# A change to a kernel

A Trainium2 kernel in raw Bass for eight cores. Each change is traced through the code before it is run; then its result is given, and at the end why.

## The inputs

From the reference program:

~~~python
kernel_name = 'mk_sandwich_d1_jaxref_1024_a1d1f6'
def setup_inputs(seed: int = 0):
    np.random.seed(seed)
    _w = jnp.asarray
    def _L0_attn_setup():
        import math
        import jax, jax.numpy as jnp
        import numpy as np
        B, T, E, H, L = (2, 2048, 1024, 16, 1024)
        key = jax.random.key(seed)
        ks = jax.random.split(key, 11)
        w = lambda k, shape: jax.random.normal(k, shape, jnp.float32) * 0.02
        return {'x': jax.random.normal(ks[0], (B, T, E), jnp.float32), 'Wq': w(ks[1], (E, E)), 'bq': jnp.zeros((E,), jnp.float32), 'Wk': w(ks[2], (E, E)), 'bk': jnp.zeros((E,), jnp.float32), 'Wv': w(ks[3], (E, E)), 'bv': jnp.zeros((E,), jnp.float32), 'Wl': w(ks[4], (E, L)), 'bl': jnp.zeros((L,), jnp.float32), 'Wo': w(ks[5], (L, E)), 'bo': jnp.zeros((E,), jnp.float32)}
    _L0_attn_in = _L0_attn_setup()
    def _L0_ffn_setup():
        import jax, jax.numpy as jnp
        import numpy as np
        B, S, D = (8, 4096, 1024)
        E, R, K = (6, 16, 2)
        key = jax.random.key(seed)
        ks = jax.random.split(key, 9)
        sc = 0.02
        return {'x': jax.random.normal(ks[0], (B, S, D), jnp.float32), 'base_W': jax.random.normal(ks[1], (D, D), jnp.float32) * sc, 'base_b': jax.random.normal(ks[2], (D,), jnp.float32) * sc, 'shared_A': jax.random.normal(ks[3], (R, D), jnp.float32) * sc, 'shared_B': jax.random.normal(ks[4], (D, R), jnp.float32) * sc, 'routed_A': jax.random.normal(ks[5], (E, R, D), jnp.float32) * sc, 'routed_B': jax.random.normal(ks[6], (E, D, R), jnp.float32) * sc, 'router_W': jax.random.normal(ks[7], (E, D), jnp.float32) * sc, 'router_b': jax.random.normal(ks[8], (E,), jnp.float32) * sc}
    _L0_ffn_in = _L0_ffn_setup()
    _d = {
        "L0_attn_x": _L0_attn_in["x"],
        "L0_attn_Wq": _L0_attn_in["Wq"],
        "L0_attn_bq": _L0_attn_in["bq"],
        "L0_attn_Wk": _L0_attn_in["Wk"],
        "L0_attn_bk": _L0_attn_in["bk"],
        "L0_attn_Wv": _L0_attn_in["Wv"],
        "L0_attn_bv": _L0_attn_in["bv"],
        "L0_attn_Wl": _L0_attn_in["Wl"],
        "L0_attn_bl": _L0_attn_in["bl"],
        "L0_attn_Wo": _L0_attn_in["Wo"],
        "L0_attn_bo": _L0_attn_in["bo"],
        "L0_ffn_base_W": _L0_ffn_in["base_W"],
        "L0_ffn_base_b": _L0_ffn_in["base_b"],
        "L0_ffn_shared_A": _L0_ffn_in["shared_A"],
        "L0_ffn_shared_B": _L0_ffn_in["shared_B"],
        "L0_ffn_routed_A": _L0_ffn_in["routed_A"],
        "L0_ffn_routed_B": _L0_ffn_in["routed_B"],
        "L0_ffn_router_W": _L0_ffn_in["router_W"],
        "L0_ffn_router_b": _L0_ffn_in["router_b"],
    }
    _x0 = _d["L0_attn_x"]
    _d["L0_attn_x"] = jax.random.normal(jax.random.fold_in(jax.random.key(seed), 1), (16, 2048, 1024), dtype=_x0.dtype)
    del _x0
    return _d
~~~

## The kernel

This version passes the check below. Parts that the changes do not touch are left out, as marked.

~~~python
import numpy as np
import ml_dtypes
from contextlib import ExitStack
import concourse.bass as bass
import concourse.mybir as mybir
from concourse.bass_utils import run_bass_kernel_spmd
F32 = mybir.dt.float32
BF16 = mybir.dt.bfloat16
U32 = mybir.dt.uint32
AF = mybir.ActivationFunctionType
ALU = mybir.AluOpType
NSEQ = 2
T = 2048
D = 1024
NCH = 8
SLT = 512
# ... lines 17 to 20 left out
NT = NSEQ * 16
NSTEP = NSEQ * 8 * 8 * 8
NM = NSTEP // 2
NU = 120
PARTS = {"q": 8, "k": 8, "v0": 8, "v1": 8, "fv": 8, "bo": 8, "z": 8, "y": 9, "h": 1,
# ... lines 26 to 35 left out
def score_end(seq, tq, j):
    return 8 * ((j * 8 + tq) if seq == 0 else (64 + tq * 8 + j)) + 8
class Plan:
# ... lines 39 to 46 left out
        self.due, self.mark = {}, {}
# ... lines 48 to 51 left out
        self.kqn, self.kqslot, self.kqcount = 0, {}, [0] * 4
        self.von, self.voslot, self.vocount = 0, {}, [0] * 4
# ... lines 54 to 58 left out
        self.filler = []
# ... lines 60 to 76 left out
    def later(self, dm, st):
        if self.tail:
            self.emit(st)
        else:
            self.due.setdefault(self.m + dm, []).append(st)
    def tick(self):
        for st in self.due.pop(self.m, []):
            self.emit(st)
    def past(self, name, dm):
        return lambda: self.tail or name in self.mark and self.m >= self.mark[name] + dm
# ... lines 87 to 95 left out
    def emit(self, st):
        kind = st[0]
        if kind in PARTS:
# ... lines 99 to 107 left out
        elif kind == "ln":
            n = len(self.ln_no)
            self.ln_no[st[1:]] = n
            xs = n % (4 if self.front else 2)
            self.xn_slot[st[1:]] = xs
            self.xn_wait[st[1:]] = self.xn_free[xs]
# ... lines 114 to 116 left out
        elif kind == "ln3":
            self.mark["x", st[1]] = self.m
            self.rstd("x", st[1])
        elif kind == "ga":
            self.mark["ga", st[1]] = self.m
            self.gates += 4
        elif kind == "gb":
            self.mark["gb", st[1]] = self.m
# ... lines 125 to 130 stand in the diff
            u = st[1]
            self.u_done.setdefault(u % 8, []).append(self.m)
        self.steps.append(st)
    def group_end(self, key):
        kind = key[0]
        if kind in ("ti", "fv", "v0") or kind == "k" and key[1] == 0:
# ... lines 137 to 144 stand in the diff
                self.k_direct.setdefault(mo, []).append(key)
            else:
                self.kq_slot(key)
# ... lines 148 to 181 left out
    def kq_slot(self, key):
        s = self.kqn % 4
        self.kqn += 1
        self.kqcount[s] += 1
        self.kqslot[key] = (s, self.kqcount[s])
    def parts(self, *key):
        cost = {"h": 8 * NA / 512.0}.get(key[0], 1.0)
        return [(cost, key + (i,), None) for i in range(PARTS[key[0]])]
    def run(self, pieces):
        for _, st, _ in pieces:
            self.emit(st)
    def add(self, st, cost=0.0, ready=None):
        self.filler.append((cost, st, ready))
    @staticmethod
    def held(group, ready):
        return [(group[0][0], group[0][1], ready)] + group[1:]
    @staticmethod
    def within(group, item, at=4):
# ... lines 200 to 239 left out
        for sl in range(3):
# ... lines 241 to 245 left out
        for sl in range(4):
# ... lines 247 to 249 left out
    def head_pair(self, j):
        out = []
        for sl in range(4):
# ... lines 253 to 260 left out
            else:
                out += self.parts("q", 0, sl, j)
            out += self.parts("v0", sl, j)
        return out
# ... lines 265 to 271 stand in the diff
            if sl == 3:
                qs.append([(0.0, ("late", "bw"), None)])
            qs += [self.parts("v1", sl, tt, jh) for tt in range(4) for jh in range(2)]
# ... lines 275 to 284 left out
        filler = self.filler
        self.need = {}
# ... lines 287 to 295 left out
        self.need[1] = len(filler)
        cost0 = lambda: sum(c for c, _, _ in filler)
        whole = cost0() + 6 * 96 + sum(c for b in ones for c, _, _ in b)
# ... lines 299 to 304 stand in the diff
                filler += ones.pop(0)
        self.n_in = len(filler)
        self.total0 = cost0()
    def u_ready(self, n):
        if n >= NT - 2:
            return ("ul", n) in self.mark and self.m >= self.mark["ul", n] + 1
        p = n // 2
        return p in self.u_done and len(self.u_done[p]) == (8 if n < 16 else 1) and self.m >= self.u_done[p][-1] + 1
    def build_second_half(self):
# ... lines 314 to 320 stand in the diff
            filler += parts("bo", h)
        add(("tu", 0, 0), 2.0, past(("l", 0), 2))
        def late(n):
            return n == NT - 4
        def t3_of(n):
            return [(2.0, ("t3", n, 0), past(("x", n), 3))]
# ... lines 327 to 338 left out
        for n in range(NT - 2):
# ... lines 340 to 348 left out
            elif late(n + 1):
                self.at_late = len(filler)
                add(("lu", n + 1), 0.0, u_ready(n + 1))
                add(("lu", n + 2), 0.0, u_ready(n + 2))
            z1 = parts("z", n, 1)
            filler += z1[:4] + (t3_of(n - 1) if n > 0 else []) + z1[4:6]
# ... lines 355 to 360 stand in the diff
                filler += y0[:2] + th_of(n - 2) + y0[2:6] + h + y0[6:] + y1[:4] + (tu if late(n + 1) else [])
            else:
                filler += h
                y1 = []
            filler += y1[4:6]
            add(("ln3", n), 0.0, past(("z", n), 3))
# ... lines 367 to 389 left out
    def build_stream(self):
        filler, n_in = self.filler, self.n_in
# ... lines 392 to 394 left out
        n_all = len(filler)
# ... lines 396 to 398 left out
        def rate_of(m):
# ... lines 400 to 402 left out
            if m < NM - 31:
                return min(max(left, 0.0) / (NM - 31.0 - m), 6.0)
            if m < NM - 15:
                return min(max(left + part2, 0.0) / (NM - 15.0 - m), 6.0)
            return 5.5
# ... lines 408 to 414 stand in the diff
                if n_all - len(filler) > n_in:
                    queued += cost
            self.steps.append(("qk", 2 * m))
# ... lines 418 to 420 left out
            while filler and credit > 0 and (filler[0][2] is None or filler[0][2]()):
                cost, st, _ = filler.pop(0)
# ... lines 423 to 434 left out
    def values(self, g):
        u, s, end, seq, tq, j, half = where(g)
# ... lines 437 to 439 left out
        if seq == 0:
            self.later(1, ("ust", u))
            if tq == 7:
                self.whole_pairs.add(j)
                self.steps.append(("kv", j, tuple(self.k_store.get(j, [])), tuple(self.v_store.get(j, []))))
        elif j == 7 and half is not None:
            self.mark["ul", NT - 2 + half] = self.m
# ... lines 447 to 454 stand in the diff
        filler, emit, parts = self.filler, self.emit, self.parts
        c, d = NT - 2, NT - 1
        def drain(keep, units=1e9):
            while len(filler) > keep and units > 0:
                cost, st, _ = filler.pop(0)
                emit(st)
# ... lines 461 to 484 left out
def build_nc():
    nc = bass.Bass("TRN2", target_bir_lowering=False, detect_race_conditions=False)
    dx = nc.dram_tensor("x", [NSEQ, T, D], F32, kind="ExternalInput").ap()
    dw = {n: nc.dram_tensor(n, [D, D], F32, kind="ExternalInput").ap()
          for n in ("wq", "wkT", "wvT", "wl", "wo", "bwT")}
    dastk = nc.dram_tensor("astk", [D, NA], F32, kind="ExternalInput").ap()
    dbstk = nc.dram_tensor("bstk", [112, D], F32, kind="ExternalInput").ap()
    dbcols = nc.dram_tensor("bcols", [128, 32], F32, kind="ExternalInput").ap()
    drows = nc.dram_tensor("rows", [2, D], F32, kind="ExternalInput").ap()
# ... lines 494 to 502 stand in the diff
        base = (nc.sbuf_base + 31) // 32 * 32
        ctx.enter_context(nc.sbuf_tensor("slab", [128, 212480], mybir.dt.uint8))
        def place(name, off, shape, dt):
            return nc.alloc_sbuf_tensor_at(name, [128] + shape, dt, offset=base + off)
        wq_sb = place("wq_sb", 0, [NCH, D], BF16)
        wkl_sb = place("wkl_sb", 16384, [NCH, D], BF16)
# ... lines 509 to 514 left out
        xfm = [place("xfm%d" % i, X0 + 8192 * i, [NCH, SLT], BF16) for i in range(4)]
        X1 = 147968
        wl_sb = place("wl_sb", X1, [NCH, D], BF16)
        q0_sb = [place("q0_sb%d" % i, 164352 + 4096 * i, [T], BF16) for i in range(2)]
        p_sb = [place("p_sb%d" % i, 172544 + 2048 * i, [1024], BF16) for i in range(4)]
        xst = [place("xst%d" % i, 180736 + 4096 * i, [D], F32) for i in range(3)]
        xn = [place("xn%d" % i, 193024 + 2048 * i, [D], BF16) for i in range(2)]
        xst += [place("xst%d" % (3 + i), 168448 + 4096 * i, [D], F32) for i in range(3)]
        xn += [place("xn%d" % (2 + i), 197120 + 2048 * i, [D], BF16) for i in range(2)]
# ... lines 524 to 529 stand in the diff
        astk = place("astk_sb", X0 + 24576, [NCH, NA], BF16)
        bstk = place("bstk_sb", X0 + 26464, [D], BF16)
        urow = [place("urow%d" % i, X0 + 28544 + 2048 * i, [D], BF16) for i in range(2)]
        wo_sb = place("wo_sb", 0, [NCH, D], BF16)
        bw_sb = place("bw_sb", 16384, [NCH, D], BF16)
        x2 = [place("x2_%d" % i, 32768 + 4096 * i, [D], F32) for i in range(4)]
# ... lines 536 to 551 left out
        bcols = sm("bcols_sb", [32], F32)
# ... lines 553 to 556 left out
        st = {k: [sm("st%s%d" % (k, i), [14], F32) for i in range(4)] for k in "axzy"}
# ... lines 558 to 576 left out
        def new(name):
            return ctx.enter_context(nc.semaphore(name))
        full = [new("full%d" % i) for i in range(8)]
        empt = [new("empty%d" % i) for i in range(8)]
        def filled(key):
            b, n = P.at[key]
            return full[b], n
        def emptied(key):
            b, n = P.at[key]
            return empt[b], n
        scores, exps, values, norms, recips = (new(n) for n in ("scores", "exps", "values", "norms", "recips"))
        xn0_ok, xn1_ok, xn3_ok, xn3_last = (new(n) for n in ("xn0_ok", "xn1_ok", "xn3_ok", "xn3_last"))
        stat = {k: new("stat_" + k) for k in "axzy"}
        aggr = {k: new("aggr_" + k) for k in "axzy"}
        rstd = new("rstd")
        zapp, zsum, yapp, ysum = (new(n) for n in ("zapp", "zsum", "yapp", "ysum"))
        zapp_l, zsum_l, yapp_l, ysum_l = (new(n) for n in ("zapp_l", "zsum_l", "yapp_l", "ysum_l"))
# ... lines 594 to 604 stand in the diff
        q_us = [new("q_us%d" % i) for i in range(2)]
        q_ur = [new("q_ur%d" % i) for i in range(2)]
        q_y = [new("q_y%d" % i) for i in range(2)]
        FRONT_END = ("fb", "v", 1)
        X0_LAST = ("v0", 3, 7)
        IN1_LAST = ("v1", 3, 3, 1)
        ROW2 = {0: 2, 1: 1}
        def xfm_of(seq, sl):
            return sl if seq == 0 else 4 + sl % 2
# ... lines 614 to 624 left out
        def _(t):
# ... lines 626 to 631 left out
            def one(key, i, n, cols, lhs, rhs):
                r = t.matmul(ps(key)[:, 0:cols], lhs, rhs, start=(i == 0), stop=(i == n - 1))
                if i == n - 1:
                    r.then_inc(full[P.at[key][0]], 1)
# ... lines 636 to 641 left out
            for step in P.steps:
                kind, key = step[0], step[:-1]
                if kind == "qk":
                    g = step[1]
                    u, s, _, seq, tq, j, half = where(g)
# ... lines 647 to 652 left out
                    if seq == 0 and tq == 0 and s % 2 == 0:
                        t.wait_ge(*emptied(("k", 0, s // 2, j)))
                    if seq == 0 and tq % 2 == 0 and s == 0:
                        t.wait_ge(*emptied(("q", 0, tq // 2, j)))
                    if seq == 1 and tq == 0 and s == 0:
                        if j in P.k_store:
# ... lines 659 to 666 stand in the diff
                        t.wait_ge(empt[2 * slot], P.front_fills[2 * slot])
                        t.wait_ge(empt[2 * slot + 1], P.front_fills[2 * slot + 1])
                    for ci in range(n):
# ... lines 670 to 675 left out
                    r.then_inc(scores, 1)
                elif kind == "pv":
                    g = step[1]
                    u, s, end, seq, tq, j, half = where(g)
# ... lines 680 to 682 left out
                    if seq == 0 and tq == 0 and s % 2 == 0:
                        t.wait_ge(*emptied(("v0", s // 2, j)))
                    if seq == 1 and tq == 0 and s == 0:
                        if j in P.v_store:
                            t.wait_ge(q_vl[j], 16 * len(v_quads(P.v_store[j])))
                        for kk in P.v_direct.get(j, [])[-2:]:
                            t.wait_ge(*emptied(kk))
# ... lines 690 to 727 left out
                elif kind == "fv":
# ... lines 729 to 734 left out
                    one(key, k, NCH, 512, wvT_sb[:, k, i * 128:(i + 1) * 128], wl_sb[:, k, h * 512:(h + 1) * 512])
                elif kind == "ti":
                    _, seq, tt, _ = step
                    t.wait_ge(*xn_done(seq, tt))
                    wait_bank(key)
                    transposes(key, xn[P.xn_slot[seq, tt]])
# ... lines 741 to 749 stand in the diff
                        wait_bank(key)
                    one(key, k, NCH, SLT, wkl_sb[:, k, mo * 128:(mo + 1) * 128], xfm[xfm_of(seq, sl)][:, k, :])
# ... lines 752 to 766 stand in the diff
                        if sl == 0 and j == 0:
                            for ii in range(NCH):
                                t.wait_ge(*emptied(("fv", ii, 1)))
# ... lines 770 to 800 left out
                elif kind == "z":
                    _, n, h, k = step
                    if k == 0:
                        if h == 0:
                            t.wait_ge(*emptied(("tu", n)))
# ... lines 806 to 815 left out
                elif kind == "h":
                    n = step[1]
                    t.wait_ge(*emptied(("t3", n)))
# ... lines 819 to 828 left out
                elif kind == "y":
                    _, n, h, k = step
                    if k == 0:
                        if h == 0:
                            t.wait_ge(*emptied(("t3", n)))
# ... lines 834 to 836 left out
                    if k == NCH and h == 0:
                        t.wait_ge(*emptied(("th", n)))
# ... lines 839 to 843 left out
        def _(v):
# ... lines 845 to 850 left out
            def leave(key, out, in_):
                v.wait_ge(*filled(key))
                v.tensor_copy(out, in_).then_inc(empt[P.at[key][0]], 1)
            def biased(key, out, col, scale):
                v.wait_ge(*filled(key))
                v.tensor_scalar(out, ps(key), col, scale, ALU.add, ALU.mult).then_inc(empt[P.at[key][0]], 1)
            def stats(kind, n, half, src):
                r = v.bn_stats(st[kind][n % 4][:, 6 * half:6 * half + 6], src)
                if half == 1:
                    r.then_inc(stat[kind], 1)
                    v.wait_ge(stat[kind], n + 1)
                    v.bn_aggr(st[kind][n % 4][:, 12:14], st[kind][n % 4][:, 0:12]).then_inc(aggr[kind], 1)
            v.wait_ge(q_const, 48)
            for step in P.steps:
                kind, key = step[0], step[:-1]
                last = kind in PARTS and step[-1] == PARTS[kind] - 1
                if kind == "pv":
                    g = step[1]
                    u, s, end, seq, tq, j, half = where(g)
# ... lines 870 to 878 left out
                    if seq == 0:
                        o = u0[u % 4][:]
                        if u >= 4:
                            v.wait_ge(q_u0[u % 4], 16 * (u // 4))
                    else:
# ... lines 884 to 887 left out
                        if u == 64:
                            v.wait_ge(*filled(X0_LAST))
# ... lines 890 to 899 left out
                elif kind == "fb":
                    _, n, h, _ = step
                    o = (0 if n == "k" else 8) + 4 * h
                    v.wait_ge(*filled(key))
                    v.tensor_tensor(bklc[:, o:o + 4], ps(key)[:, 0:4], bcols[:, 24 + 4 * h:28 + 4 * h],
                                    ALU.add).then_inc(empt[P.at[key][0]], 1)
# ... lines 906 to 908 left out
                elif kind == "ln":
                    _, seq, tt = step
                    slot, count, _ = P.xslot[seq, tt]
# ... lines 912 to 915 left out
                    v.wait_ge(q_x[slot], 16 * count)
                    stats("a", n, 0, xst[slot][:, 0:512])
                    stats("a", n, 1, xst[slot][:, 512:1024])
                elif kind == "ti" and P.ev[key] == "V":
# ... lines 920 to 925 stand in the diff
                    _, _, sl, mo, _ = step
                    if sl == 0 and mo == 0:
                        v.wait_ge(*emptied(("fb", "k", 1)))
                    biased(key, k_sb[:, mo, sl * SLT:(sl + 1) * SLT], bklc[:, mo:mo + 1], 1.0)
                elif kind == "k" and last and step[1] == 1:
                    _, _, sl, mo, _ = step
                    if key in P.kqslot:
                        s, count = P.kqslot[key]
                        if count > 1:
                            v.wait_ge(q_kq[s], 16 * (count - 1))
                        biased(key, kq[s][:], bklc[:, mo:mo + 1], 1.0)
                    else:
                        v.wait_ge(values, score_end(0, 7, mo))
                        biased(key, k_sb[:, mo, sl * SLT:(sl + 1) * SLT], bklc[:, mo:mo + 1], 1.0)
                elif kind == "q" and last and step[1] == 0:
                    _, _, sl, mo, _ = step
                    if mo == 1 and sl == 0:
                        v.wait_ge(xn0_ok, 16)
# ... lines 944 to 949 stand in the diff
                    if count > 1:
                        v.wait_ge(q_kq[s], 16 * (count - 1))
                    else:
                        v.wait_ge(*filled(P.xn_free[2 + s // 2]))
                    biased(key, kq[s][:], bcols[:, mo:mo + 1], 0.125)
# ... lines 955 to 961 left out
                elif kind == "v1" and last:
# ... lines 963 to 966 left out
                    v.wait_ge(*filled(key))
                    if nd:
                        v.wait_ge(values, score_end(0, 7, jh * 4 + nd - 1))
                        dst = v_sb[:, jh * 4:jh * 4 + nd, tok * 130:(tok + 1) * 130]
                        r = v.tensor_copy(dst.rearrange("p j (h c) -> p j h c", h=2)[:, :, :, 0:64], src[:, 0:nd])
                    if nd < 4:
                        s, count = P.voslot[key]
                        if count > 1:
                            v.wait_ge(q_vo[s], 16 * (count - 1))
# ... lines 976 to 980 left out
                elif kind == "fold_end":
                    for h in range(2):
                        v.wait_ge(*emptied(("fb", "v", h)))
# ... lines 984 to 989 left out
                elif kind == "bo" and last:
# ... lines 991 to 993 left out
                    v.wait_ge(*filled(key))
                    v.tensor_tensor(bo_t[:, h * 512:(h + 1) * 512], ps(key), bo_t[:, h * 512:(h + 1) * 512],
                                    ALU.add).then_inc(empt[P.at[key][0]], 1)
                elif kind == "tu":
                    n = step[1]
                    if n >= 2:
# ... lines 1000 to 1005 stand in the diff
                    if n == 0 and h == 0:
                        for i in range(2):
                            v.wait_ge(*emptied(("bo", i)))
# ... lines 1009 to 1011 left out
                    v.wait_ge(*filled(key))
                    v.tensor_tensor(o, ps(key), bo_t[:, h * 512:(h + 1) * 512],
                                    ALU.add).then_inc(empt[P.at[key][0]], 1)
                    v.wait_ge(*emptied(key))
                    stats("z", n, h, o)
                elif kind == "zadd":
                    i = step[1]
                    slot, count, _ = P.xslot["u", NT - 1]
                    o = x2[(NT - 1) % 4][:, i * 512:(i + 1) * 512]
                    if i == 0:
                        v.wait_ge(q_x[slot], 16 * count)
                    v.wait_ge(zapp_l, i + 1)
                    v.tensor_tensor(o, o, xst[slot][:, i * 512:(i + 1) * 512], ALU.add).then_inc(zsum_l, 1)
# ... lines 1025 to 1031 left out
                elif kind == "t3":
                    n = step[1]
                    if n >= 2:
                        v.wait_ge(*filled(("y", n - 2, 1)))
                    leave(key, x3fm[n % 2][:], psb(key).rearrange("p (c t) -> p c t", c=NCH))
                elif kind == "h":
                    s = step[1] % 2
                    v.wait_ge(*filled(key))
# ... lines 1040 to 1058 left out
                elif kind == "gb":
# ... lines 1060 to 1066 left out
                    if n >= 2:
                        v.wait_ge(*filled(("th", n - 2)))
# ... lines 1069 to 1078 left out
                elif kind == "th":
                    n = step[1]
                    if n >= 2:
                        v.wait_ge(*filled(("y", n - 2, 1)))
                    leave(key, hT[n % 2][0:112, :], psb(key)[0:112, 0:128])
                elif kind == "y" and last:
# ... lines 1085 to 1088 left out
                    v.wait_ge(*filled(key))
                    v.tensor_tensor(o, ps(key), bb_t[:, h * 512:(h + 1) * 512],
                                    ALU.add).then_inc(empt[P.at[key][0]], 1)
                    v.wait_ge(*emptied(key))
                    stats("y", n, h, o)
                elif kind == "yadd":
# ... lines 1095 to 1097 left out
                    v.tensor_tensor(o, o, x2[(NT - 1) % 4][:, i * 512:(i + 1) * 512], ALU.add).then_inc(ysum_l, 1)
        @block.scalar
        def _(a):
            def leave(key, out, in_):
                a.wait_ge(*filled(key))
# ... lines 1103 to 1109 left out
            for step in P.steps:
                kind, key = step[0], step[:-1]
                last = kind in PARTS and step[-1] == PARTS[kind] - 1
                if kind == "qk":
                    g = step[1]
                    a.wait_ge(scores, g + 1)
# ... lines 1116 to 1124 left out
                elif kind == "ln" and step[1] == 0:
                    _, seq, tt = step
                    n, slot = P.ln_no[seq, tt], P.xslot[seq, tt][0]
                    if P.xn_wait[seq, tt]:
                        a.wait_ge(*filled(P.xn_wait[seq, tt]))
# ... lines 1130 to 1136 left out
                elif kind == "k" and last and step[1] == 0 and P.ev[key] == "S":
                    _, _, sl, mo, _ = step
                    a.wait_ge(*emptied(("fb", "k", mo // 4)))
                    a.wait_ge(*filled(key))
# ... lines 1141 to 1149 left out
                elif kind == "ln3" and step[1] == NT - 1:
                    n = NT - 1
                    a.wait_ge(*filled(("t3", n - 2)))
# ... lines 1153 to 1163 left out
        def _(g):
            def rstd_of(kind, n):
                s_, r_, c = st[kind][n % 4], rs[kind][n % 4], 3 * P.rs_no[kind, n]
                g.wait_ge(aggr[kind], n + 1)
                g.tensor_scalar(r_[:, 0:1], s_[:, 13:14], EPS, None, ALU.add).then_inc(rstd, 1)
# ... lines 1169 to 1172 left out
            def apply(kind, n, out, src, done):
                r_ = rs[kind][n % 4]
                g.wait_ge(rstd, 3 * P.rs_no[kind, n])
                g.tensor_scalar(out, src, r_[:, 1:2], r_[:, 2:3], ALU.mult, ALU.add).then_inc(done, 1)
            for k in range(NCH):
                g.dma_start(out=wkT_sb[:, k, :], in_=dw["wkT"][k * 128:(k + 1) * 128, :]).then_inc(q_row[k], 16)
                g.dma_start(out=wl_sb[:, k, 0:512], in_=dw["wl"][k * 128:(k + 1) * 128, 0:512]).then_inc(q_row[k], 16)
            for k in range(NCH):
                g.dma_start(out=wl_sb[:, k, 512:D],
                            in_=dw["wl"][k * 128:(k + 1) * 128, 512:D]).then_inc(q_row[NCH + k], 16)
# ... lines 1183 to 1186 left out
            for h, sem in enumerate((q_wq0, q_wq1)):
# ... lines 1188 to 1193 left out
            for step in P.steps:
                kind, key = step[0], step[:-1]
                last = kind in PARTS and step[-1] == PARTS[kind] - 1
                if kind == "ln":
# ... lines 1198 to 1200 left out
                    if seq == 1:
                        g.wait_ge(*filled(P.xn_wait[seq, tt]))
                        apply("a", n, xn[P.xn_slot[seq, tt]][:], xst[slot][:], xn1_ok)
                elif kind == "fold_end":
                    g.wait_ge(*filled(FRONT_END))
# ... lines 1206 to 1212 stand in the diff
                elif kind == "late":
                    g.wait_ge(*filled(("k", 1, 3, 7)))
                    g.dma_start(out=bw_sb[:], in_=wsrc("bwT")).then_inc(q_bw, 16)
                elif kind == "z" and last and step[2] == 1:
                    n = step[1]
                    slot, count, _ = P.xslot["u", n]
                    rstd_of("z", n)
                    if n < NT - 1:
                        apply("z", n, x2[n % 4][:], x2[n % 4][:], zapp)
                        g.wait_ge(zapp, n + 1)
                        g.wait_ge(q_x[slot], 16 * count)
                        g.tensor_tensor(x2[n % 4][:], x2[n % 4][:], xst[slot][:], ALU.add).then_inc(zsum, 1)
                elif kind == "ln3":
                    n = step[1]
                    rstd_of("x", n)
                    if n < NT - 1:
                        if n >= 2:
                            g.wait_ge(*filled(("t3", n - 2)))
# ... lines 1231 to 1236 left out
                elif kind == "ysum":
# ... lines 1238 to 1241 left out
                    g.tensor_tensor(y_sb[n % 2][:], y_sb[n % 2][:], x2[n % 4][:], ALU.add).then_inc(ysum, 1)
        @block.sync
        def _(y):
            y.dma_start(out=identb[:], in_=didb).then_inc(q_const, 16)
            y.dma_start(out=bcols[:], in_=dbcols).then_inc(q_const, 16)
            y.dma_start(out=small[:], in_=dsm).then_inc(q_const, 16)
            y.wait_ge(q_wvTa, 16)
            def load_x(key, seq, tt):
                slot, _, old = P.xslot[key]
                if old is not None and old[0] == "xn":
                    y.wait_ge(*xn_done(*old[1]))
# ... lines 1253 to 1277 stand in the diff
                    y.wait_ge(*emptied(key))
                    y.dma_start(out=k_scr[mo, :, sl * SLT:(sl + 1) * SLT], in_=kq[s][:]).then_inc(q_kq[s], 16)
                elif kind == "v1" and last and key in P.voslot:
                    _, sl, tt, jh, _ = step
                    nd, s = P.direct[key], P.voslot[key][0]
                    y.wait_ge(*emptied(key))
                    y.dma_start(out=v_scr[jh * 4 + nd:jh * 4 + 4, :, sl * 4 + tt, :].rearrange("j p c -> p j c"),
# ... lines 1285 to 1290 stand in the diff
                    _, j, ks, vs = step
                    y.wait_ge(values, score_end(0, 7, j))
                    for kk in ks:
                        s, count = P.kqslot[kk]
                        y.wait_ge(q_kq[s], 16 * count)
                        sl = kk[2]
                        y.dma_start(out=k_sb[:, j, sl * SLT:(sl + 1) * SLT],
                                    in_=k_scr[j, :, sl * SLT:(sl + 1) * SLT]).then_inc(q_kl[j], 16)
                    for quad in v_quads(vs):
                        t0, n = quad[0][0], len(quad)
                        assert [tok for tok, _ in quad] == list(range(t0, t0 + n))
                        for _, kk in quad:
                            s, count = P.voslot[kk]
                            y.wait_ge(q_vo[s], 16 * count)
# ... lines 1305 to 1314 stand in the diff
                    y.wait_ge(norms, u + 1)
                    y.dma_start(out=u_scr[0, 2 * tq:2 * tq + 2, :, j * 128:(j + 1) * 128].rearrange("t p c -> p t c"),
                                in_=u0[u % 4][:]).then_inc(q_u0[u % 4], 16)
# ... lines 1318 to 1322 left out
                elif kind == "lu":
                    n = step[1]
                    p = n // 2
                    if n == 0:
                        y.wait_ge(*filled(IN1_LAST))
                    if n >= 2:
                        y.wait_ge(*filled(("tu", n - 2)))
                    if n < 16:
                        y.wait_ge(q_u0[p % 4], 16 * ((56 + p) // 4 + 1))
# ... lines 1332 to 1351 left out
def _prep(inp):
# ... lines 1353 to 1372 left out
    bcols = np.zeros((128, 32), np.float32)
# ... lines 1374 to 1393 left out
~~~

## The check

Each version is built for the chip and then run in the instruction-level simulator with its race detector on. The run must end, and the outputs must be finite and agree with the reference within bounds. A version can fail by a data race, a semaphore race, a deadlock, NaN or inf, wrong values, a read of memory that it has not written, or a refusal by the build. The simulator fills memory that was never written with NaN and refuses most reads of bytes that still belong to an earlier tile.

## Change 1, to the kernel above

~~~diff
--- before.py
+++ after.py
@@ -125,6 +125,8 @@
             self.gates += 4
         elif kind == "ffn0":
             self.gates += 4
+        elif kind == "wl":
+            self.mark[st] = self.m
         elif kind == "lu":
             self.mark["l", st[1]] = self.m
         elif kind == "ust":
@@ -137,8 +139,15 @@
             self.ev[key] = self.evict_engine()
         if kind == "ti":
             self.xn_free[self.xn_slot[key[1:]]] = key
+        elif kind == "q" and key[1:3] == (1, 0):
+            self.kq_slot(key)
         elif kind == "q" and key[1] == 1:
-            self.kq_slot(key)
+            _, _, sl, mo = key
+            if mo < NCH - 1:
+                self.later(1, ("wl", sl, mo + 1))
+            elif sl < 3:
+                self.later(1, ("xl", sl + 1))
+                self.later(1, ("wl", sl + 1, 0))
         elif kind == "k" and key[1] == 1:
             _, _, sl, mo = key
             if mo in self.whole_pairs:
@@ -265,7 +274,7 @@
     def build_first_half(self):
         ones = []
         for sl in range(4):
-            qs = [self.parts("q", 1, sl, mo) for mo in range(NCH)]
+            qs = [self.parts("q", 1, 0, mo) for mo in range(NCH)] if sl == 0 else [[(0.0, ("xs", sl), None)]]
             if sl == 3:
                 qs.append([(0.0, ("late", "wo"), None)])
             qs += [self.parts("k", 1, sl, mo) for mo in range(NCH)]
@@ -299,6 +308,8 @@
         for j in range(2, 8):
             filler += self.head_pair(j)
             self.need[j] = len(filler)
+            if j == 2:
+                self.add(("ws",))
             if j == 7:
                 self.add(("x0_end",))
             while ones and (j == 7 or cost0() < whole * j / 8.0):
@@ -314,7 +325,19 @@
         filler, add, parts, past, held = self.filler, self.add, self.parts, self.past, self.held
         def u_ready(n):
             return lambda: self.u_ready(n)
+        late_q = [(sl, mo) for sl in range(1, 4) for mo in range(NCH)]
+        self.q_need = {}
+        def q_of():
+            if not late_q:
+                return
+            sl, mo = late_q.pop(0)
+            slot_free = NM // 2 + 64 * (sl - 1) + 1
+            group = parts("q", 1, sl, mo)
+            filler.extend(held(group, lambda: self.m >= slot_free and self.past(("wl", sl, mo), 2)()))
+            if mo == NCH - 1:
+                self.q_need[NM // 2 + 64 * sl] = len(filler)
         add(("ffn0",))
+        self.due[NM // 2 + 2] = [("xl", 1), ("wl", 1, 0)]
         add(("lu", 0), 0.0, u_ready(0))
         add(("lu", 1), 0.0, u_ready(1))
         for h in range(2):
@@ -355,6 +378,10 @@
             if n > 1:
                 gates(n - 2, 1)
             filler += z1[6:]
+            if n > 0:
+                q_of()
+            if n in (7, 19):
+                q_of()
             h = h_of(n - 1) if n > 0 else []
             if n > 1:
                 y0, y1 = y_of(n - 2, 0), y_of(n - 2, 1)
@@ -408,7 +435,8 @@
         for m in range(NM):
             self.m = m
             self.tick()
-            while m % 32 == 0 and n_all - len(filler) < (n_in if m == NM // 2 else self.need.get(m // 32, 0)):
+            while m % 32 == 0 and n_all - len(filler) < (n_in if m == NM // 2 else self.need.get(
+                    m // 32, self.q_need.get(m, 0))):
                 cost, st, _ = filler.pop(0)
                 self.emit(st)
                 credit -= cost
@@ -447,8 +475,6 @@
         elif j == 7:
             self.steps.append(("usb", 8 + tq))
             self.u_done[8 + tq] = [self.m]
-            if tq % 2 == 1 and tq // 2 + 2 < 4:
-                self.later(2, ("ldq", tq // 2 + 2))
     def build_last(self):
         self.tail = True
         self.ring, self.rn = list(range(8)), 0
@@ -494,9 +520,11 @@
     dsm = nc.dram_tensor("small", [128, 16], F32, kind="ExternalInput").ap()
     didb = nc.dram_tensor("identbf", [128, 128], BF16, kind="ExternalInput").ap()
     dout = nc.dram_tensor("out", [NSEQ, T, D], F32, kind="ExternalOutput").ap()
-    q_scr = nc.dram_tensor("q_scr", [4, 128, NCH, SLT], BF16, kind="Internal").ap()
+    q_scr = nc.dram_tensor("q_scr", [128, NCH, SLT], BF16, kind="Internal").ap()
     k_scr = nc.dram_tensor("k_scr", [NCH, 128, T], BF16, kind="Internal").ap()
     u_scr = nc.dram_tensor("u_scr", [NSEQ, 16, 128, D], BF16, kind="Internal").ap()
+    w_scr = nc.dram_tensor("w_scr", [NCH, 128, NCH, 128], BF16, kind="Internal").ap()
+    x_scr = nc.dram_tensor("x_scr", [4, 128, NCH, SLT], BF16, kind="Internal").ap()
     v_scr = nc.dram_tensor("v_scr", [NCH, 128, 16, 130], BF16, kind="Internal").ap()
     P = Plan()
     with ExitStack() as ctx:
@@ -524,6 +552,8 @@
         kq = [place("kq%d" % i, 197120 + 1024 * i, [SLT], BF16) for i in range(4)]
         vout = [place("vout%d" % i, 201216 + 1056 * i, [4, 130], BF16) for i in range(4)]
         u0 = [place("u0_%d" % i, 205440 + 512 * i, [2, 128], BF16) for i in range(4)]
+        xq = place("xq", 197120, [NCH, SLT], BF16)
+        wqb = place("wqb", 205312, [NCH, 128], BF16)
         xfm += [place("xfm%d" % (4 + i), X1 + 8192 * i, [NCH, SLT], BF16) for i in range(2)]
         u_sb = [place("u_sb%d" % i, X0 + 4096 * i, [2, D], BF16) for i in range(2)]
         q_sb = [place("q_sb%d" % i, X0 + 8192 + 8192 * i, [NCH, SLT], BF16) for i in range(2)]
@@ -594,11 +624,13 @@
         ones_ok, bvlb_ok, gate_v, gate_e, hm_ok = (new(n) for n in ("ones_ok", "bvlb_ok", "gate_v", "gate_e", "hm_ok"))
         q_const, q_bkv, q_wvTa, q_wvTb, q_wq0, q_wq1, q_wo, q_bw, q_lora, q_rows = (
             new("q_" + n) for n in ("const", "bkv", "wvTa", "wvTb", "wq0", "wq1", "wo", "bw", "lora", "rows"))
+        q_ws, q_xl, q_wl = (new("q_" + n) for n in ("ws", "xl", "wl"))
+        q_xs = [None] + [new("q_xs%d" % i) for i in range(1, 4)]
         q_row = [new("q_row%d" % i) for i in range(2 * NCH)]
         q_x = [new("q_x%d" % i) for i in range(6)]
         q_kq = [new("q_kq%d" % i) for i in range(4)]
         q_vo = [new("q_vo%d" % i) for i in range(4)]
-        q_ql = [new("q_ql%d" % i) for i in range(2)]
+        q_ql = new("q_ql")
         q_kl = [new("q_kl%d" % i) for i in range(NCH)]
         q_vl = [new("q_vl%d" % i) for i in range(NCH)]
         q_u0 = [new("q_u0_%d" % i) for i in range(4)]
@@ -659,8 +691,11 @@
                             t.wait_ge(q_kl[j], 16 * len(P.k_store[j]))
                         for kk in P.k_direct.get(j, []):
                             t.wait_ge(*emptied(kk))
-                    if seq == 1 and tq % 2 == 0 and j == 0 and s == 0:
-                        t.wait_ge(q_ql[(tq // 2) % 2], 16 * (tq // 4 + 1))
+                    if seq == 1 and tq == 0 and j == 0 and s == 0:
+                        t.wait_ge(q_ql, 16)
+                    if seq == 1 and tq in (2, 4, 6) and j == 0 and s == 0:
+                        for mo in range(NCH):
+                            t.wait_ge(*emptied(("q", 1, tq // 2, mo)))
                     if g >= 2:
                         t.wait_ge(exps, g - 1)
                     else:
@@ -741,9 +776,9 @@
                 elif kind == "k":
                     _, seq, sl, mo, k = step
                     if k == 0:
-                        if seq == 0 and mo == 0:
+                        if mo == 0 and (seq == 0 or sl > 0):
                             for tt in range(4):
-                                t.wait_ge(*emptied(("ti", 0, 4 * sl + tt)))
+                                t.wait_ge(*emptied(("ti", seq, 4 * sl + tt)))
                         if (seq, sl, mo) == (0, 0, 0):
                             for i in range(NCH):
                                 t.wait_ge(*emptied(("fk", 1, i)))
@@ -752,15 +787,22 @@
                 elif kind == "q":
                     _, seq, sl, mo, k = step
                     if k == 0:
-                        if seq == 1 and mo == 0:
+                        if seq == 1 and mo == 0 and sl == 0:
                             for tt in range(4):
-                                t.wait_ge(*emptied(("ti", 1, 4 * sl + tt)))
+                                t.wait_ge(*emptied(("ti", 1, tt)))
+                        if seq == 1 and sl > 0:
+                            if mo == 0:
+                                t.wait_ge(q_xl, 16 * sl)
+                            t.wait_ge(q_wl, 16 * (NCH * (sl - 1) + mo + 1))
                         if seq == 0 and sl == 0 and mo == 0:
                             t.wait_ge(q_wq0, 16)
                         if (seq, sl, mo) == (1, 0, 4):
                             t.wait_ge(q_wq1, 16)
                         wait_bank(key)
-                    one(key, k, NCH, SLT, wq_sb[:, k, mo * 128:(mo + 1) * 128], xfm[xfm_of(seq, sl)][:, k, :])
+                    if seq == 1 and sl > 0:
+                        one(key, k, NCH, SLT, wqb[:, k, :], xq[:, k, :])
+                    else:
+                        one(key, k, NCH, SLT, wq_sb[:, k, mo * 128:(mo + 1) * 128], xfm[xfm_of(seq, sl)][:, k, :])
                 elif kind == "v0":
                     _, sl, j, i = step
                     if i == 0:
@@ -920,6 +962,8 @@
                     _, seq, tt, _ = step
                     if seq == 1 and tt % 4 == 0:
                         v.wait_ge(*filled(FRONT_END if tt < 8 else ("v1", tt // 4 - 2, 3, 1)))
+                    if seq == 1 and tt == 12:
+                        v.wait_ge(q_xs[1], 16)
                     leave(key, xfm[xfm_of(seq, tt // 4)][:, :, (tt % 4) * 128:(tt % 4 + 1) * 128],
                           psb(key).rearrange("p (c t) -> p c t", c=NCH))
                 elif kind == "k" and last and step[1] == 0 and P.ev[key] == "V":
@@ -944,6 +988,13 @@
                     if mo > 1:
                         v.wait_ge(scores, score_end(0, 2 * sl + 1, mo - 2))
                     biased(key, q0_sb[mo % 2][:, sl * SLT:(sl + 1) * SLT], bcols[:, mo:mo + 1], 0.125)
+                elif kind == "q" and last and step[2] > 0:
+                    _, _, sl, mo, _ = step
+                    if mo == 0 and sl == 1:
+                        v.wait_ge(*filled(X0_LAST))
+                    elif mo == 0:
+                        v.wait_ge(scores, score_end(1, 2 * (sl - 2) + 1, 7))
+                    biased(key, q_sb[sl % 2][:, mo, :], bcols[:, mo:mo + 1], 0.125)
                 elif kind == "q" and last:
                     _, _, sl, mo, _ = step
                     s, count = P.kqslot[key]
@@ -1000,6 +1051,7 @@
                         v.wait_ge(*filled(("z", n - 2, 1)))
                     else:
                         v.wait_ge(*filled(IN1_LAST))
+                        v.wait_ge(q_xs[3], 16)
                     leave(key, ut[n % 2][:], psb(key).rearrange("p (c t) -> p c t", c=NCH))
                 elif kind == "z" and last:
                     _, n, h, _ = step
@@ -1206,7 +1258,10 @@
                     g.memset(v_sb[:, 4:8, :].rearrange("p j (t c) -> p j t c", c=65)[:, :, :, 64:65],
                              1.0).then_inc(ones_ok, 1)
                 elif kind == "late" and step[1] == "wo":
-                    g.wait_ge(*filled(("q", 1, 3, 7)))
+                    g.wait_ge(*filled(("q", 1, 0, 7)))
+                    g.wait_ge(*filled(("q", 0, 3, 7)))
+                    g.wait_ge(*filled(X0_LAST))
+                    g.wait_ge(q_ws, 16)
                     g.dma_start(out=wo_sb[:], in_=wsrc("wo")).then_inc(q_wo, 16)
                     g.dma_start(out=astk[:], in_=dastk.rearrange("(k p) o -> p k o", p=128)).then_inc(q_lora, 16)
                     g.dma_start(out=bstk[0:112, :], in_=dbstk).then_inc(q_lora, 16)
@@ -1253,25 +1308,16 @@
                 elif old is not None:
                     y.wait_ge(zsum, old[1] + 1)
                 y.dma_start(out=xst[slot][:], in_=dx[seq, tt * 128:(tt + 1) * 128, :]).then_inc(q_x[slot], 16)
-            def load_q(sl):
-                if sl < 2:
-                    y.wait_ge(*filled(X0_LAST))
-                else:
-                    y.wait_ge(scores, score_end(1, 2 * (sl - 2) + 1, 7))
-                for s in range(4):
-                    y.wait_ge(q_kq[s], 16 * max(P.kqslot["q", 1, sl, mo][1] for mo in range(NCH)
-                                                if P.kqslot["q", 1, sl, mo][0] == s))
-                y.dma_start(out=q_sb[sl % 2][:], in_=q_scr[sl]).then_inc(q_ql[sl % 2], 16)
             for step in P.steps:
                 kind, key = step[0], step[:-1]
                 last = kind in PARTS and step[-1] == PARTS[kind] - 1
                 if kind == "px":
                     load_x(step[1:], step[1], step[2])
-                elif kind == "q" and last and step[1] == 1:
+                elif kind == "q" and last and step[1:3] == (1, 0):
                     _, _, sl, mo, _ = step
                     s = P.kqslot[key][0]
                     y.wait_ge(*emptied(key))
-                    y.dma_start(out=q_scr[sl, :, mo, :], in_=kq[s][:]).then_inc(q_kq[s], 16)
+                    y.dma_start(out=q_scr[:, mo, :], in_=kq[s][:]).then_inc(q_kq[s], 16)
                 elif kind == "k" and last and key in P.kqslot:
                     _, _, sl, mo, _ = step
                     s = P.kqslot[key][0]
@@ -1285,6 +1331,7 @@
                                 in_=vout[s][:, nd:4, :]).then_inc(q_vo[s], 16)
                 elif kind == "rows":
                     y.wait_ge(*filled(("v1", 2, 3, 1)))
+                    y.wait_ge(q_xs[2], 16)
                     for i, dst in enumerate((bo_t, bb_t)):
                         y.dma_start(out=dst[:], in_=drows[i:i + 1, :].to_broadcast([128, D])).then_inc(q_rows, 16)
                 elif kind == "kv":
@@ -1305,10 +1352,43 @@
                         y.dma_start(out=v_sb[:, j, t0 * 130:(t0 + n) * 130],
                                     in_=v_scr[j, :, t0:t0 + n].rearrange("p t c -> p (t c)")).then_inc(q_vl[j], 16)
                 elif kind == "x0_end":
-                    load_q(0)
-                    load_q(1)
-                elif kind == "ldq":
-                    load_q(step[1])
+                    y.wait_ge(*filled(X0_LAST))
+                    for mo in range(4, NCH):
+                        s, count = P.kqslot["q", 1, 0, mo]
+                        y.wait_ge(q_kq[s], 16 * count)
+                    y.dma_start(out=q_sb[0][:], in_=q_scr).then_inc(q_ql, 16)
+                elif kind == "ws":
+                    y.wait_ge(q_wq0, 16)
+                    y.wait_ge(q_wq1, 16)
+                    y.dma_start(out=w_scr.rearrange("m p k c -> p k m c"),
+                                in_=wq_sb[:].rearrange("p k (m c) -> p k m c", c=128)).then_inc(q_ws, 16)
+                elif kind == "xs":
+                    sl = step[1]
+                    for tt in range(4):
+                        y.wait_ge(*emptied(("ti", 1, 4 * sl + tt)))
+                    y.dma_start(out=x_scr[sl], in_=xfm[xfm_of(1, sl)][:]).then_inc(q_xs[sl], 16)
+                elif kind == "xl":
+                    sl = step[1]
+                    if sl == 1:
+                        for i in range(4):
+                            y.wait_ge(q_kq[i], 16 * P.kqcount[i])
+                            y.wait_ge(q_vo[i], 16 * P.vocount[i])
+                        y.wait_ge(q_xs[1], 16)
+                    else:
+                        y.wait_ge(q_xs[sl], 16)
+                        y.wait_ge(*filled(("q", 1, sl - 1, 7)))
+                    y.dma_start(out=xq[:], in_=x_scr[sl]).then_inc(q_xl, 16)
+                elif kind == "wl":
+                    _, sl, mo = step
+                    if (sl, mo) == (1, 0):
+                        y.wait_ge(q_ws, 16)
+                        for i in range(4):
+                            y.wait_ge(q_u0[i], 16 * 16)
+                    elif mo == 0:
+                        y.wait_ge(*filled(("q", 1, sl - 1, 7)))
+                    else:
+                        y.wait_ge(*filled(("q", 1, sl, mo - 1)))
+                    y.dma_start(out=wqb[:], in_=w_scr[mo]).then_inc(q_wl, 16)
                 elif kind == "ust":
                     u = step[1]
                     _, _, _, _, tq, j, _ = where(8 * u)
~~~

### Trace

1. Hunks in order.
   - `emit` marks "wl".
   - `group_end`: of the q groups only q(1,0,·) takes a kq slot; later ones schedule "wl" and "xl".
   - `build_first_half`: seq-1 slices 1..3 get "xs" in place of q; "ws" follows head pair 2.
   - `build_second_half`: 24 late q groups, a `q_need` table, and a preset `due[NM//2+2]`.
   - `build_stream` consults `q_need`; "ldq" goes.
   - DRAM: `q_scr` shrinks; `w_scr` and `x_scr` are new.
   - SBUF: `xq` at 197120, `wqb` at 205312.
   - Semaphores: q_ws, q_xl, q_wl, q_xs[1..3]; `q_ql` becomes single.
   - PE waits change for qk, k and q.
   - Vector: new waits at ti 12 and ut, and a direct q eviction to `q_sb`.
   - GpSimd "late wo" has new waits.
   - Sync: `load_q` goes; ws, xs, xl, wl arrive; "rows" waits q_xs[2].

2. Count of late groups. `late_q` holds 3*8 = 24. `q_of` runs for n = 1..29, twice at 7 and 19. Slice 1 is taken by n=1..7 (6+2 = 8), slice 2 by n=8..15, slice 3 by n=16,17,18,19,19,20,21,22. All 24 are taken. `q_need` keys are 256+64*sl = 320, 384, 448. Seq 1 has 64 scores steps per tq, hence 32 values of m per tq; tq=2 starts at m=320, tq=4 at 384, tq=6 at 448. The forced emission therefore falls just before the qk that needs the slice.
   `slot_free`, `sl` and `mo` are locals of each call, so the lambdas do not share a late binding.

3. Overlap of the new buffers. `xq` is 8*512*2 = 8192 bytes: 197120..205312. `wqb` is 2048 bytes: 205312..207360. `kq` ends at 201216; `vout` runs 201216..205440; `u0` runs 205440..207488. So `xq` covers kq and almost all of vout; `wqb` covers the last 128 bytes of vout[3] and most of u0. Both end under 212480.
   Is an old DMA still reading there? "xl" for slice 1 waits q_kq[i] at 16*kqcount and q_vo[i] at 16*vocount, the full totals. "wl" (1,0) waits q_u0[i] at 256: 64 units over 4 slots, 16 each of 16. The vout[3] tail closes because xl(1) precedes wl(1,0) on the same queue and its waits have already passed. Whether unprinted placements share these bytes cannot be seen.

4. Can the sync queue block on itself at wl(1,0)? It needs the store of u=63 already issued. `values` schedules that by `self.later(1, ("ust", u))`. The last seq-0 qk is g=511, at m=255. If its pv falls at m=256, ust comes at m=257, ahead of the preset list at 258. If pv lagged one m more, ust would be appended behind wl and the queue would hang. Lines 423-434 are left out; the margin fits a lag of one m. The xl waits concern DMAs issued from fillers forced out by `n_in` at m=256, which precede.

5. Streaming chain. wl(1,0) raises q_wl to 16. PE waits `16 * (NCH * (sl - 1) + mo + 1)` = 16 for (1,0), 32 for (1,1), 128 for (1,7), 144 for (2,0), 384 for (3,7). Each next wl waits `filled` of the preceding group, whose last matmul finishes after every read of `wqb`; the Trainium skill states that matmuls complete in program order. So one load at a time is in flight per semaphore. xl(2) waits q(1,1,7) filled before overwriting `xq`, and q_xl is 32 before slice 2 reads.
   If m=320 forces a group before its wl is in the list, PE waits while sync reaches the wl; that wl needs only an earlier group, so the printed waits form no cycle.

6. `q_sb` reuse. Slice 1 goes to q_sb[1] (X0+16384, the old xfm[2]) after X0_LAST. Slice 2 goes to q_sb[0] after score_end(1,1,7) = 8*(64+15)+8 = 640, i.e. scores through m=319; its group is held to m≥321. Slice 3 waits score_end(1,3,7) = 768, m=383, held to 385. PE waits `emptied` of all eight evictions before tq 2, 4 and 6. Slice 0 still comes through DRAM, with q_ql at 16.

7. Slice 0 through kq. q(1,0,0..7) uses the slots first: counts 1 for mo 0..3, 2 for mo 4..7. `x0_end` waits 16*2 on all four, and the vector engine waited for count 1 before refilling each slot, so all eight stores are covered. A third use waits q_kq ≥ 32 before writing, so no later increment can stand in for these.

8. Moved waits on ti. The removed q groups carried the wait on ti for slices 1..3. The changed `if mo == 0 and (seq == 0 or sl > 0)` puts it on k. Slice 0 keeps it in q, which precedes k(1,0). Closed.

9. xfm lifetimes. `xfm_of` sends slices 1 and 3 to xfm[5], 0 and 2 to xfm[4]. ti 12 rewrites xfm[5] after v1 of slice 1 and q_xs[1]. "rows" waits q_xs[2]; ut waits q_xs[3]. ti 8 overwrites slice 0, which is never stored. Could ScalarE evict ti 12 and skip the wait? The existing WAR wait sits in the same vector branch; `evict_engine` is left out.

10. `wo_sb` over `wq_sb`. "late wo" now waits q(1,0,7), q(0,3,7), X0_LAST and q_ws. Those are the last readers: PE for both sequences and the copy to `w_scr`. The astk and bstk loads go to xfm[3], guarded by X0_LAST. Could GpSimd block before X0_LAST's inputs are produced? Late wo stands about 64+3*128 = 448 units into ones, plus ti; at j=6 the budget admits roughly 380, so it falls after head pair 7.

11. `w_scr` contents: the store gives w_scr[m,p,k,c] = wq[p,k,128m+c], and `wqb[:, k, :]` from w_scr[mo] equals the old lhs slice. Values agree. The store's destination has four dims (p, k, m, c), with 256-byte runs; other printed DMAs have at most three. The descriptor count, about 8192/16 = 512 per engine, is far under the limit that the Trainium skill gives. Whether the builder takes the fourth dim is not shown; the skill does not say.

12. Weighing. The riskiest new access is `wqb` over `u0`; `y.wait_ge(q_u0[i], 16 * 16)` closes it for data, leaving only the unseen pv lag for a hang. The four-dim store is a second residual risk. No printed line leads to a failure, so a pass is forecast.

Verdict before the run: it passes the check (chance of passing: 72 in 100).

### Result

The version passed the check. It also gave the right result on a Trainium2 chip.

## Why change 1 passed

A near version deadlocked:

~~~text
DeadlockException: Deadlock detected!
simulate(): machine quiescent with 5 timeline(s) still parked — deadlock:
  Core 0: SP waits for an instruction of its own.
  Core 0: SP is stuck at I-27100 (EventSemaphore, just before kernel.py:1391): q_u0_1 (Sem211) is 240 and must be >= 256. SP I-27110 (DMACopy, kernel.py:1396) would add 16, but comes 10 instructions after this wait, on the same engine.
  Core 0: PE is stuck at I-9947 (EventSemaphore, just before kernel.py:671): q_ur0 (Sem216) is 0 and must be >= 16. SP I-27106 (DMACopy, kernel.py:1415) would add 16, but comes 6 instructions after I-27100, where SP is stuck; 14 more instructions would add to it.
[cut]
~~~

From that version to this one:

~~~diff
--- before.py
+++ after.py
@@ -338,6 +338,5 @@
                 self.q_need[NM // 2 + 64 * sl] = len(filler)
         add(("ffn0",))
-        add(("xl", 1))
-        add(("wl", 1, 0))
+        self.due[NM // 2 + 2] = [("xl", 1), ("wl", 1, 0)]
         add(("lu", 0), 0.0, u_ready(0))
         add(("lu", 1), 0.0, u_ready(1))
@@ -380,6 +379,7 @@
                 gates(n - 2, 1)
             filler += z1[6:]
-            q_of()
-            if n % 4 == 2:
+            if n > 0:
+                q_of()
+            if n in (7, 19):
                 q_of()
             h = h_of(n - 1) if n > 0 else []
~~~

The easiest place to break was loading `wqb` over the `u0` buffers. `wl` (1,0) runs `y.wait_ge(q_u0[i], 16 * 16)`, and the stores that raise these semaphores are issued by the same sync queue. The code fixes the rule: a queue stays at a wait, so every increment it needs from its own queue must stand earlier in `P.steps`.

The near version added `xl` and `wl` as fillers right after `ffn0`. Fillers may run ahead of m=256, since `n_in` is only a minimum. The message shows this: q_u0_1 is 240, which is 15 stores. The sixteenth on that slot is u=1+4*15=61, and its DMACopy comes 10 instructions later on SP. PE then waits for q_ur0, a load also behind SP's wait.

`self.due[NM // 2 + 2] = [("xl", 1), ("wl", 1, 0)]` ties both to m=258. The last seq-0 scores are g=511 at m=255, and each `ust` is scheduled one m after its values. The pass shows that the last store comes before `wl`. The lag itself stands in left-out lines. The wait then covers all 64 stores, so `wqb` cannot overwrite one still being read.

The trace in hindsight. The forecast was right. Step 4 decided it: it found the self-wait on SP and the margin of one m, with the pv lag unseen. The result settles that lag, and step 11's four-dimensional store, which built and ran.

Step 5 is false where it says "that wl needs only an earlier group, so the printed waits form no cycle". SP is in order, so a step ahead of that `wl`, such as `lu` with `y.wait_ge(*filled(("tu", n - 2)))`, could wait for PE work behind the stuck group. The run met no such cycle.

Steps 9 (`evict_engine`) and 10 ("roughly 380", whose starting cost is left out) rested partly on unseen lines or an estimate. Step 3's "last 128 bytes of vout[3]" is wrong: 1056 is only the stride, and a [4, 130] BF16 tile has 1040 bytes, so vout[3] ends at 205424 and `wqb` covers 112 bytes of it. The `q_vo` waits cover these all the same. The other recounted numbers hold: 24 groups, 640, 768, 384.

To carry over. When a change makes a queue wait for the completion of DMAs that the same queue issues, check in the emission order that every one is issued before the wait. A filler list that may run ahead does not give that order; a fixed step number can.
